# Tail of the Strassen-style W product: the last product split into two column halves over two PSUM banks, with its evacuation and output DMAs split to match

A Trainium2 kernel in raw Bass, reviewed for correctness before it was run.

## The reference

~~~python
import numpy as np
import jax
import jax.numpy as jnp
def _softmax(x, axis=-1):
    return jax.nn.softmax(x, axis=axis)
def _gelu(x):
    return jax.nn.gelu(x, approximate=True)
def _silu(x):
    return jax.nn.silu(x)
def _sigmoid(x):
    return jax.nn.sigmoid(x)
def _layernorm(x, axis=-1, eps=1e-05):
    m = jnp.mean(x, axis=axis, keepdims=True)
    v = jnp.var(x, axis=axis, keepdims=True)
    return (x - m) / jnp.sqrt(v + eps)
def _scatter_add(tgt, idx, src, axis=0):
    return tgt.at[idx].add(src)
def _segment_sum(src, seg, n):
    return jax.ops.segment_sum(src, seg, n)
kernel_name = 'mk_gnn_preln_d2_gnn_r8_d3d61d'
def setup_inputs(seed: int=0):
    np.random.seed(seed)
    _w = jnp.asarray
    def _rec_inputs():
        import jax
        import jax.numpy as jnp
        _gk = jax.random.key(seed)
        x = 0.5 + 0.2886 * jax.random.normal(jax.random.fold_in(_gk, 1), (1250, 1024), jnp.float32)
        src = jax.random.randint(jax.random.fold_in(_gk, 2), (20000,), 0, 1250, jnp.int32)
        dst = jax.random.randint(jax.random.fold_in(_gk, 3), (20000,), 0, 1250, jnp.int32)
        _o = jnp.argsort(dst, stable=True)
        src = src[_o]
        dst = dst[_o]
        edge_weight = jax.random.uniform(jax.random.fold_in(_gk, 12), (20000,), jnp.float32, 0.0, 0.999998)
        return (x, src, dst, edge_weight)
    x, src, dst, edge_weight = _rec_inputs()
    def _L0_gnn_setup():
        import jax, jax.numpy as jnp
        import numpy as np
        N_NODES = 6250
        N_EDGES = 100000
        IN_SIZE = 1024
        EMB = 500
        key = jax.random.key(seed)
        ks = jax.random.split(key, 9)
        x = jax.random.uniform(ks[0], (N_NODES, IN_SIZE), dtype=jnp.float32)
        edge_index = jax.random.randint(ks[1], (2, N_EDGES), 0, N_NODES, dtype=jnp.int32)
        edge_weight = jax.random.uniform(ks[2], (N_EDGES,), dtype=jnp.float32)
        s = 0.05
        wenc = jax.random.normal(ks[3], (EMB, IN_SIZE), dtype=jnp.float32) * s
        benc = jax.random.normal(ks[4], (EMB,), dtype=jnp.float32) * s
        wdec = jax.random.normal(ks[5], (IN_SIZE, EMB), dtype=jnp.float32) * s
        bdec = jax.random.normal(ks[6], (IN_SIZE,), dtype=jnp.float32) * s
        conv_weight = jax.random.normal(ks[7], (EMB, EMB), dtype=jnp.float32) * 0.1
        lin_weight = jax.random.normal(ks[8], (EMB, EMB), dtype=jnp.float32) * 0.1 + jnp.eye(EMB, dtype=jnp.float32)
        return {'x': x, 'edge_index': edge_index, 'edge_weight': edge_weight, 'wenc': wenc, 'benc': benc, 'wdec': wdec, 'bdec': bdec, 'conv_weight': conv_weight, 'lin_weight': lin_weight}
    _L0_gnn_all = _L0_gnn_setup()
    _L0_gnn_in = {k: v for k, v in _L0_gnn_all.items() if k in ('wenc', 'benc', 'wdec', 'bdec', 'conv_weight', 'lin_weight')}
    del _L0_gnn_all
    def _L1_gnn_setup():
        import jax, jax.numpy as jnp
        import numpy as np
        N = 2500
        E = 40000
        D_IN = 1024
        D_OUT = 1024
        key = jax.random.key(seed)
        k1, k2, k3, k4 = jax.random.split(key, 4)
        x = jax.random.normal(k1, (N, D_IN), dtype=jnp.float32)
        edge_index = jax.random.randint(k2, (2, E), 0, N, dtype=jnp.int64)
        W = jax.random.normal(k3, (D_OUT, D_IN), dtype=jnp.float32) * (1.0 / np.sqrt(D_IN))
        b = jax.random.normal(k4, (D_OUT,), dtype=jnp.float32) * 0.01
        return {'x': x, 'edge_index': edge_index, 'W': W, 'b': b}
    _L1_gnn_all = _L1_gnn_setup()
    _L1_gnn_in = {k: v for k, v in _L1_gnn_all.items() if k in ('W', 'b')}
    del _L1_gnn_all
    return {'x': x, 'src': src, 'dst': dst, 'edge_weight': edge_weight, 'L0_gnn_wenc': _L0_gnn_in['wenc'], 'L0_gnn_benc': _L0_gnn_in['benc'], 'L0_gnn_wdec': _L0_gnn_in['wdec'], 'L0_gnn_bdec': _L0_gnn_in['bdec'], 'L0_gnn_conv_weight': _L0_gnn_in['conv_weight'], 'L0_gnn_lin_weight': _L0_gnn_in['lin_weight'], 'L1_gnn_W': _L1_gnn_in['W'], 'L1_gnn_b': _L1_gnn_in['b']}
def reference(x, src, dst, edge_weight, L0_gnn_wenc, L0_gnn_benc, L0_gnn_wdec, L0_gnn_bdec, L0_gnn_conv_weight, L0_gnn_lin_weight, L1_gnn_W, L1_gnn_b):
    import jax
    import jax.numpy as jnp
    def _L0_gnn_ref(x, edge_index, edge_weight, wenc, benc, wdec, bdec, conv_weight, lin_weight):
        import jax, jax.numpy as jnp
        import numpy as np
        N_NODES = 6250
        N_EDGES = 100000
        IN_SIZE = 1024
        EMB = 500
        h = jax.nn.sigmoid(x @ wenc.T + benc)
        h2 = h @ conv_weight
        src, dst = (edge_index[0], edge_index[1])
        msgs = h2[src] * edge_weight[:, None]
        agg = jax.ops.segment_sum(msgs, dst, num_segments=x.shape[0])
        hout = agg + h @ lin_weight.T
        p = hout @ wdec.T + bdec
        return p
    def _L1_gnn_ref(x, edge_index, W, b):
        import jax, jax.numpy as jnp
        import numpy as np
        N = 2500
        E = 40000
        D_IN = 1024
        D_OUT = 1024
        num_nodes = x.shape[0]
        self_idx = jnp.arange(num_nodes, dtype=edge_index.dtype)
        ei = jnp.concatenate([edge_index, jnp.stack([self_idx, self_idx], axis=0)], axis=1)
        row, col = (ei[0], ei[1])
        h = jnp.einsum('nd,od->no', x, W) + b
        deg = jnp.zeros((num_nodes,), dtype=h.dtype).at[row].add(1.0)
        deg_inv_sqrt = deg ** (-0.5)
        norm = deg_inv_sqrt[row] * deg_inv_sqrt[col]
        msg = norm[:, None] * h[col]
        out = jax.ops.segment_sum(msg, row, num_segments=num_nodes)
        return out
    edge_index = jnp.stack([src, dst])
    h = jnp.maximum(_layernorm(x, axis=-1), 0.0)
    x = x + _L0_gnn_ref(h, edge_index, edge_weight, L0_gnn_wenc, L0_gnn_benc, L0_gnn_wdec, L0_gnn_bdec, L0_gnn_conv_weight, L0_gnn_lin_weight)
    h = jnp.maximum(_layernorm(x, axis=-1), 0.0)
    x = x + _L1_gnn_ref(h, edge_index, L1_gnn_W, L1_gnn_b)
    return x
_drawn_inputs = setup_inputs
def setup_inputs(seed=0):
    import zlib
    import numpy as np
    out = dict(_drawn_inputs(seed))
    spreads = {}
    factors = {'L0_gnn_benc': 2.943, 'L0_gnn_bdec': 8.0, 'L1_gnn_b': 64.0}
    for name, (base, spread) in spreads.items():
        noise = np.random.default_rng([zlib.crc32(name.encode()), seed]).standard_normal(out[name].shape)
        drawn = base * np.exp(spread * noise) if base else spread * noise
        out[name] = jnp.asarray(drawn.astype(out[name].dtype))
    for name, factor in factors.items():
        out[name] = (out[name] * factor).astype(out[name].dtype)
    return out
~~~

## The kernel before

This version passed the check below.

Parts that the change does not touch are left out, as marked.

~~~python
from contextlib import ExitStack
import concourse.bass as bass
from concourse import mybir
ALU = mybir.AluOpType
ACT = mybir.ActivationFunctionType
AX = mybir.AxisListType.X
F32 = mybir.dt.float32
F32R = mybir.dt.float32r
F16 = mybir.dt.float16
BF16 = mybir.dt.bfloat16
I32 = mybir.dt.int32
N = 1250
E = 20000
DIM = 1024
EMB = 500
PB = 125
NB = 10
FB = 4
KB = 8
NG = 5
GN = 250
NWIN = 250
WD = 5
WE = 128
STEP = 8
NSAMP = E // STEP
KEYS = WD * NB
GB = 2
BATCH = 4 * GB
HW = NWIN // 2 + 1
NBATCH = (NWIN + BATCH - 1) // BATCH
NU = NWIN // WD
EPS = 1e-5
GSCALE = 1024.0
MAGIC = 12582912.0
CH = E // PB
SCRATCH = 4096
NXN = 6
NHOT = 3
WARM = 60
BANKS = [(0, 0, 500), (1, 500, 1000), (2, 1000, 1250)]
SBUF0 = 4224
R1 = 5984
RA = R1 + 13120
A_SLOT = 10016
RC = RA + NG * A_SLOT
RH = RC + 25024
H_SLOT = 8000
RW = RH + NG * H_SLOT
RZ = RW + 32000
Z_SLOT = 16000
RN = RZ + 2 * Z_SLOT
RX = RN + 4064
RG = RW + NB * 4096
RB = RG + NB * 4096
REND = 225152
QUART = 8192
UNIT = 2016
RFREE = R1 + 7 * QUART
ORDER = (5, 2, 1, 6, 3, 4, 7)
TERMS = {5: ((0, 0, -1), (0, 1, 1)), 2: ((1, 0, 1), (1, 1, -1)), 1: ((0, 0, 1), (1, 1, 1)), 6: ((1, 1, 1),),
         3: ((0, 1, 1), (1, 1, 1)), 4: ((0, 0, 1), (1, 0, 1)), 7: ((0, 0, 1),)}
FINAL = ((3, 0, 1), (3, 1, 1), (4, 1, 0), (7, 0, 0))
# ... lines 64 to 87 left out
def build(nc, x, src, dst, ew, dst_s, sd_rows, w_rows, wenc, benc, conv, lin, wdec, W, b, out):
    ctx = ExitStack()
    def sem(name):
        return ctx.enter_context(nc.semaphore(name))
# ... lines 92 to 131 left out
    C = at("C", RC, [128, NB, N], F16)
# ... lines 133 to 180 left out
    RQ = RFREE + 3 * UNIT
# ... lines 182 to 184 left out
    B_OF = {5: "B22", 2: "B11", 1: "S1", 6: "S6", 3: "B12", 4: "B21", 7: "S7"}
# ... lines 186 to 207 left out
    ps_all = ctx.enter_context(nc.psum_tensor("ps", [128, 8, 512], F32))
    ps = [ps_all[:, i, :] for i in range(8)]
    rows_d = nc.dram_tensor("rows_scratch", (2, N), F32).ap()
    dinv_d = nc.dram_tensor("dinv_scratch", (1, N), F32).ap()
    x1_d = nc.dram_tensor("x1_scratch", (NB, PB, DIM), F32).ap()
    clo_d = nc.dram_tensor("clo_scratch", (NB, PB, NB * PB), F16).ap()
    SLOTS = [("enc", g, f) for g in range(NG) for f in range(FB)] + [("conv", k) for k in range(NB)]
    NE = NG * FB
    SPLIT = 4 * GN // WD // BATCH
# ... lines 217 to 228 left out
    V_SUMS = (0, 1, 2, 4)
# ... lines 230 to 241 left out
    SEQ = [("u", u, k) for u in range(NG) for k in range(KB)] + [("w", u, m) for u in range(NG) for m in ORDER]
    bank8 = {item: (2 + n) % 8 for n, item in enumerate(SEQ)}
    before8 = {item: SEQ[n - 8] if n >= 8 else None for n, item in enumerate(SEQ)}
    def turn_bank(k, h):
        return 5 - h if k in (1, 3) else 6 + h
    def agg_bank(g, fo):
        return (g * FB + fo) % 6
    def dec_bank(k, c):
        return (2 * k + c) % 6
    def one(n):
        return [(i,) for i in range(n)]
    GF = [(g, f) for g in range(NG) for f in range(FB)]
    KC = [(k, c) for k in range(NB) for c in range(2)]
    d_d5 = signal("d_d5", [()], 16)
    d_xn = [signal(f"d_xn{i}", [(k,) for k in range(i, NB, NXN)], 16) for i in range(NXN)]
    d_we = [signal(f"d_we{f}", [()], 16) for f in range(FB)]
    d_be = signal("d_be", [()], 16)
    d_gat = [signal(f"d_gat{i}", [()], 16) for i in range(4)]
    d_cv = signal("d_cv", [()], 16)
    d_lin = signal("d_lin", [()], 16)
    d_dinv = signal("d_dinv", [()], 16)
    d_drow = signal("d_drow", [()], 16)
    d_wd = signal("d_wd", [()], 16)
    d_x1 = [signal(f"d_x1_{k}", [("x",), ("away",), ("biased",)], 16) for k in range(NB)]
    d_bb = signal("d_bb", [()], 16)
    d_B = {name: signal(f"d_{name}", [()], 16) for name in ("B22", "B11", "B12", "B21")}
    d_out = signal("d_out", [(u, half, c, i) for u in range(NG) for _, half, c in FINAL for i in range(2)], 16)
    made_p = signal("made_p", [("identf0",), ("identf",), ("thr",), ("iota",)])
    made_v = signal("made_v", [("ones",), ("thr_half",), ("identh",), ("identb",), ("loops",)])
    d16_ok = signal("d16_ok", [()])
    spread = signal("spread", [()])
    counted = signal("counted", one(2))
    row_ok = signal("row_ok", one(2))
    x_seen = signal("x_seen", [(k,) for k in V_SUMS])
    sums_ok = signal("sums_ok", [(k, what) for k in range(NB) if k not in V_SUMS for what in ("mean", "var")])
    agg_ok = signal("agg_ok", [(k,) for k in V_SUMS])
    NORMS = [(0, 2), (2, 4), (4, 6), (6, 8), (8, 10)]
    norm_of = [n for n, (c0, c1) in enumerate(NORMS) for _ in range(c0, c1)]
    rstd_ok = signal("rstd_ok", one(len(NORMS)))
    norm_ok = signal("norm_ok", one(len(NORMS)))
    BH = [(k, h) for k in range(NB) for h in range(2)]
    relu_a = signal("relu_a", [(k, h) for k in range(NB) if k != 1 for h in range(2)])
    relu_v = signal("relu_v", [(1,)])
    z_turned = signal("z_turned", BH)
    zhi_ok = signal("zhi_ok", BH)
    zlo_ok = signal("zlo_ok", BH)
    whi_p = signal("whi_p", [(0,)])
    whi_a = signal("whi_a", [(f,) for f in range(1, FB)])
    wlo_ok = signal("wlo_ok", one(FB))
    enc_done = signal("enc_done", GF)
    hhi_ok = signal("hhi_ok", GF)
    hlo_ok = signal("hlo_ok", GF)
    one_row = signal("one_row", one(4))
    key_ok = signal("key_ok", [("s",), ("key",), ("got",), ("w",)])
    key_turn = signal("key_turn", one(2))
    edge_ok = signal("edge_ok", [()])
    parts_ok = signal("parts_ok", [()])
# ... lines 299 to 322 left out
    dinv_ok = signal("dinv_ok", [()])
    va_ok = signal("va_ok", one(NB))
    turn_keys = [(g, fo, n) for (g, fo), t in turns.items() for n in range(len(t))] + [("d", 0), ("d", 1)]
    turned = signal("turned", turn_keys)
    ct_ok = signal("ct_ok", turn_keys)
    wdhi_ok = signal("wdhi_ok", one(FB))
    wdlo_ok = signal("wdlo_ok", one(FB))
    dec_done = signal("dec_done", KC)
    x1_ok = signal("x1_ok", KC)
    ve_ok = signal("ve_ok", one(NB))
    sqk_ok = signal("sqk_ok", one(NB))
    nb2_ok = signal("nb2_ok", one(NB))
    ghi_ok = signal("ghi_ok", one(NB))
    t32_ok = signal("t32_ok", KC)
    glo_p = signal("glo_p", [(k, c) for k in range(NB - 1) for c in range(2)])
    glo_v = signal("glo_v", [(NB - 1, c) for c in range(2)])
    u_done = signal("u_done", [e[1:] for e in SEQ if e[0] == "u"])
    u_put = signal("u_put", [e[1:] for e in SEQ if e[0] == "u"])
    bias_ok = signal("bias_ok", one(NB))
    Bsum_ok = signal("Bsum_ok", [(m,) for m in (1, 6, 7, 3, 4)])
    Bhi_ok = signal("Bhi_ok", [(m,) for m in ORDER])
    Blo_ok = signal("Blo_ok", [(m,) for m in ORDER])
    W_SEQ = [e[1:] for e in SEQ if e[0] == "w"]
    S_ok = signal("S_ok", [(u, m) for u in range(NG) for m in (5, 2, 1, 6, 7)])
    Shi_ok = signal("Shi_ok", W_SEQ)
    Slo_ok = signal("Slo_ok", W_SEQ)
    w_done = signal("w_done", W_SEQ)
    term_ok = signal("term_ok", [(u, m, n) for u, m in W_SEQ for n in range(len(TERMS[m]))])
    def last_term(u, m):
        return term_ok.at(u, m, len(TERMS[m]) - 1)
    g_made = signal("g_made", one(2))
    g_in = signal("g_in", one(3), 16)
    g_full, g_empty = sem("g_full"), sem("g_empty")
    g_sums = signal("g_sums", [(k, what) for k in range(NB) for what in ("sum", "turn0", "turn1")])
    g_take = signal("g_take", [(k, what) for k in range(NB) for what in ("lo", "turn0", "turn1")])
    g_put = signal("g_put", one(NB), 16)
    g_dq = signal("g_dq", [()])
    clt_in = [signal(f"clt_in{i}", [("v", k) for k in range(i, NB, 2)] + [("u", u) for u in range(NG)], 16)
              for i in range(2)]
    clt_used = signal("clt_used", [("v", k) for k in range(NB)] + [("u", u) for u in range(NG)])
    vs, As, gs = Steps(sem("vector_step")), Steps(sem("scalar_step")), Steps(sem("general_step"))
    def sync(q):
        def load_xn(k):
            q.dma_start(xn[k % NXN][:, :], x[k]).then_inc(*d_xn[k % NXN].up(k))
        def load_we(f):
            q.dma_start(we32[f][:, :, :], wenc[f]).then_inc(*d_we[f].up())
        q.dma_start(d5[0:5, :], dst_s).then_inc(*d_d5.up())
        load_xn(0)
        load_xn(1)
        load_we(0)
# ... lines 373 to 405 left out
        q.dma_start(dinv_row[0:PB, :], dinv_d.to_broadcast([PB, N])).then_inc(*d_drow.up())
        q.wait_ge(*agg_done.at(1, FB - 1))
        q.dma_start(wd32[:, :, :], wdec).then_inc(*d_wd.up())
        q.wait_ge(*agg_done.at(NG - 1, FB - 1))
        for k in range(NB):
            q.dma_start(x1[:, k, :], x[k]).then_inc(*d_x1[k].up("x"))
# ... lines 412 to 415 left out
        with q.If(general > 0):
            for k in range(NB):
                if k >= 2:
                    q.wait_ge(*clt_used.at("v", k - 2))
                load_clt(k % 2, "v", k)
        q.wait_ge(*dec_done.at(NB - 1, 1))
        q.wait_ge(*glo_p.at(NB - 2, 1))
        q.wait_ge(*glo_v.at(NB - 1, 1))
        for name, load in d_B.items():
            q.dma_start(B32[name][:, :, :], W[int(name[1]) - 1, int(name[2]) - 1]).then_inc(*load.up())
        for k in range(NB):
            q.wait_ge(*bias_ok.at(k))
            q.dma_start(x1_d[k], x1[0:PB, k, :]).then_inc(*d_x1[k].up("away"))
        with q.If(general > 0):
            for u in range(NG):
                for i in range(2):
                    q.wait_ge(*(clt_used.at("u", u - 1) if u else clt_used.at("v", NB - 1)))
                    load_clt(i, "u", u)
        q.wait_ge(*u_done.at(NG - 1, KB - 1))
        for k in range(NB):
            q.wait_ge(*d_x1[k].at("away"))
            q.dma_start(x1b[0:PB, k, :], x1_d[k]).then_inc(*d_x1[k].up("biased"))
        for u in range(NG):
            for m, half, c in FINAL:
                k, cs = 2 * u + half, slice(512 * c, 512 * c + 512)
                q.wait_ge(*term_ok.at(u, m, [t[:2] for t in TERMS[m]].index((half, c))))
                for i, (r0, r1) in enumerate(((0, 120), (120, PB))):
                    q.dma_start(out[k * PB + r0:k * PB + r1, cs], x1b[r0:r1, k, cs]).then_inc(*d_out.up(u, half, c, i))
        q.wait_ge(*d_out.at(NG - 1, 0, 0, 1))
    def gpsimd(p):
        p.memset(identf[:, :], 0.0).then_inc(*made_p.up("identf0"))
        p.wait_ge(*made_p.at("identf0"))
        p.affine_select(out=identf[:, :], in_=identf[:, :], compare_op=ALU.not_equal, fill=1.0, base=0,
                        pattern=[[-1, 128]], channel_multiplier=1).then_inc(*made_p.up("identf"))
        p.iota(thr[:, :], [[WD * HW, 2]], base=0, channel_multiplier=WD,
               allow_small_or_imprecise_dtypes=True).then_inc(*made_p.up("thr"))
        for g in range(NG - 1):
            p.memset(f32(hhi[g][:, 0, :]), 1.0).then_inc(*one_row.up(g))
        p.wait_ge(*d16_ok.at())
        p.iota(iota_s[:, :, :], [[1, 128], [0, GB]], base=0, channel_multiplier=0,
               allow_small_or_imprecise_dtypes=True).then_inc(*made_p.up("iota"))
        def gather(t):
            p.wait_ge(*row_ok.at(t))
            where = bass.IndirectOffsetOnAxis(ap=row_i[0:HW, t:t + 1], axis=0)
            p.indirect_dma_start(sdw[0:HW, t].rearrange("p a e -> p (a e)"), None, sd_rows, where
                                 ).then_inc(*d_gat[2 * t].up())
            p.indirect_dma_start(ww[0:HW, t, :], None, w_rows, where).then_inc(*d_gat[2 * t + 1].up())
        p.wait_ge(*relu_v.at(1))
        p.wait_ge(*d_we[0].at())
        p.tensor_copy(wehi[0][:, :, :], we32[0][:, :, :]).then_inc(*whi_p.up(0))
# ... lines 466 to 481 left out
        for k in range(NB):
            d_ap = C[0:PB, k, k * PB:(k + 1) * PB]
            p.tensor_tensor(d_ap, d_ap, loops[0:PB, 0:PB], ALU.add).then_inc(*diagC.up(k))
        for k in range(NB - 1):
            for c in range(2):
# ... lines 487 to 492 left out
        def row_sum(u, m):
            one_of, other, op = {5: ((0, 0), (0, 1), ALU.add), 2: ((1, 0), (1, 1), ALU.add), 1: ((0, 0), (1, 1), ALU.add),
                                 6: ((1, 0), (0, 0), ALU.subtract), 7: ((0, 1), (1, 1), ALU.subtract)}[m]
            if u:
                p.wait_ge(*w_done.at(u - 1, m))
            p.tensor_tensor(S32[m][:, :, :], quarter(u, *one_of), quarter(u, *other), op).then_inc(*S_ok.up(u, m))
        def row_lo(u, m):
            i = {3: 0, 4: 1}.get(m)
            of = S32[m][:, :, :] if i is None else quarter(u, i, i)
            o_ap = Slo[m][:, :, :] if i is None else Ulo[u][:, 4 * i:4 * i + 4, i * PB:i * PB + PB]
            p.wait_ge(*Shi_ok.at(u, m))
            p.tensor_tensor(o_ap, of, f32(Shi[W_SEQ.index((u, m)) % 6][:, :, :]), ALU.subtract).then_inc(*Slo_ok.up(u, m))
        p.wait_ge(*Blo_ok.at(3))
        p.wait_ge(*bias_ok.at(NB - 1))
        for u in range(NG):
# ... lines 508 to 511 left out
            if u == 0:
                row_lo(u, 2)
                p.wait_ge(*u_done.at(NG - 1, KB - 1))
                row_sum(u, 1)
                row_sum(u, 6)
# ... lines 517 to 524 left out
    def scalar(a):
# ... lines 526 to 643 left out
        def split_A(g, s0):
# ... lines 645 to 648 left out
            if g >= 2:
                a.wait_ge(*agg_done.at(g - 2, FB - 1))
            a.activation(Ahi[g % 2][0:PB, s0:s0 + 5, :], A32[g][0:PB, s0:s0 + 5, :], ACT.Copy).then_inc(*ahi_ok.up(g, s0))
        def agg_evac(g, fo):
            if (g, fo) == (0, 0):
                a.wait_ge(*one_row0.at())
            a.wait_ge(*agg_done.at(g, fo))
            a.activation(ouhi[g][0:PB, fo, :], ps[agg_bank(g, fo)][0:PB, 0:GN], ACT.Copy).then_inc(*ouhi_ok.up(g, fo))
        def degree(k):
# ... lines 658 to 662 left out
        def turn_put(g, fo, n, k, js):
            bank = 6 + n
            put = ps[bank][0:PB, :].bitcast(F16).rearrange("p (j c) -> p j c", c=128)[:, :, 0:PB]
            m, j0, j1 = len(js), js[0], js[-1] + 1
            a.wait_ge(*turned.at(g, fo, n))
            a.activation(C[0:PB, j0:j1, k * PB:(k + 1) * PB], put[:, 0:m], ACT.Copy)
            a.activation(C[0:PB, k, j0 * PB:j1 * PB].rearrange("p (j c) -> p j c", j=m), put[:, m:2 * m], ACT.Copy
# ... lines 670 to 689 left out
        for half in range(2):
            a.wait_ge(*turned.at("d", half))
            for i in range(5):
                k = 5 * half + i
                ins = a.activation(C[0:PB, k, k * PB:(k + 1) * PB],
                                   ps[6 + half][0:PB, :].bitcast(F16)[:, i * 128:i * 128 + PB], ACT.Copy)
            ins.then_inc(*ct_ok.up("d", half))
        def norm2_root(k):
            a.wait_ge(*ve_ok.at(k))
# ... lines 699 to 713 left out
        def u_evac(u):
            for k in range(KB):
                a.wait_ge(*u_done.at(u, k))
                a.activation(U32[u][:, k, :], ps[bank8["u", u, k]][:, 0:GN], ACT.Copy).then_inc(*u_put.up(u, k))
        def W_hi(m):
            if m in (2, 5):
# ... lines 720 to 722 left out
            if ORDER.index(m) < 5:
                for k in range(2 * ORDER.index(m), 2 * ORDER.index(m) + 2):
                    a.wait_ge(*d_x1[k].at("away"))
            a.activation(Bhi[m][:, :, :], B32[B_OF[m]][:, :, :], ACT.Copy).then_inc(*Bhi_ok.up(m))
        def row_hi(u, m):
            n = W_SEQ.index((u, m))
            if n >= 6:
                a.wait_ge(*w_done.at(*W_SEQ[n - 6]))
            if m in (3, 4):
                i = m - 3
                a.wait_ge(*u_put.at(u, KB - 1))
                of = U32[u][:, 4 * i:4 * i + 4, i * PB:i * PB + PB]
            else:
                a.wait_ge(*S_ok.at(u, m))
                of = S32[m][:, :, :]
            a.activation(Shi[n % 6][:, :, :], of, ACT.Copy).then_inc(*Shi_ok.up(u, m))
        for u in range(NG):
            u_evac(u)
            if u == 1:
                for m in (5, 2, 1):
                    W_hi(m)
            if u == 2:
                W_hi(6)
                W_hi(3)
            if u == 3:
                row_hi(0, 5)
                row_hi(0, 2)
        row_hi(0, 1)
        W_hi(4)
        row_hi(0, 6)
        W_hi(7)
        for n, (u, m) in enumerate(W_SEQ):
            if n >= 4:
                row_hi(u, m)
    def vector(v):
        v.memset(onesf[:, :], 1.0).then_inc(*made_v.up("ones"))
        v.memset(col["degx"][:, :], 0.0)
        v.memset(col["vx"][:, :], 0.0).then_inc(*vs.up())
        zeros = vs.now()
        v.wait_ge(*made_p.at("thr"))
        v.tensor_scalar(thr_half[:, :], thr[:, :], 0.5, None, ALU.subtract).then_inc(*made_v.up("thr_half"))
        v.wait_ge(*made_p.at("identf"))
        v.tensor_copy(identh[:, :], identf[:, :]).then_inc(*made_v.up("identh"))
        v.tensor_copy(identb[:, :], identf[:, :]).then_inc(*made_v.up("identb"))
        v.tensor_copy(loops[:, :], identf[:, :]).then_inc(*made_v.up("loops"))
        def norm_stats(k):
            t = xn[k % NXN]
            v.wait_ge(*d_xn[k % NXN].at(k))
            v.bn_stats(stats[0:PB, k, 0, :], t[0:PB, 0:512])
            v.bn_stats(stats[0:PB, k, 1, :], t[0:PB, 512:1024]).then_inc(*x_seen.up(k))
            v.wait_ge(*x_seen.at(k))
            v.bn_aggr(mv[0:PB, k, :], stats[0:PB, k].rearrange("p a s -> p (a s)")).then_inc(*agg_ok.up(k))
        def find_windows(t):
            v.wait_ge(*counted.at(t))
            v.tensor_scalar(cnt[0:HW, t:t + 1], cnt[0:HW, t:t + 1], 0.5, NSAMP / 2 - 1.0, ALU.mult, ALU.add).then_inc(*vs.up())
            v.wait_ge(*vs.now())
            v.tensor_scalar(row_i[0:HW, t:t + 1], cnt[0:HW, t:t + 1], 0.0, None, ALU.max).then_inc(*row_ok.up(t))
        def with_eps(c0, c1, scale=1.0):
            return v.tensor_scalar(col["ve"][0:PB, c0:c1], mv[0:PB, c0:c1, 1], scale, EPS, ALU.mult, ALU.add)
        def norm_step(n):
            c0, c1 = NORMS[n]
            cs = slice(c0, c1)
            var, d = col["ve"][0:PB, cs], col["rstd"][0:PB, cs]
            y, t, t2 = (col[name][0:PB, cs] for name in ("ry", "rt", "rt2"))
            for k in range(c0, c1):
                v.wait_ge(*(agg_ok.at(k) if k in V_SUMS else sums_ok.at(k, "var")))
# ... lines 789 to 795 left out
            v.wait_ge(*vs.now())
            v.tensor_scalar(y.bitcast(I32), var.bitcast(I32), -0.5, float(0x5F3759DF), ALU.mult, ALU.add).then_inc(*vs.up())
            for new in (y, y, d):
                v.wait_ge(*vs.now())
# ... lines 800 to 805 left out
            v.wait_ge(*rstd_ok.at(n))
            v.scalar_tensor_tensor(col["nb"][0:PB, cs], mv[0:PB, cs, 0], -1.0, d, ALU.mult, ALU.mult).then_inc(*norm_ok.up(n))
        def z_lo(k):
            g, i = divmod(k, 2)
# ... lines 810 to 848 left out
        def edge_keys():
            src_i = sdw[0:HW, :, 0, :]
            K = [k[0:HW] for k in kf]
            v.wait_ge(*d_gat[0].at())
            v.wait_ge(*d_gat[2].at())
            v.tensor_scalar(K[1], src_i, 1.0 / PB, -0.496, ALU.mult, ALU.add).then_inc(*vs.up())
            scaled = vs.now()
            v.tensor_copy(K[0], src_i)
            v.wait_ge(*scaled)
            v.tensor_scalar(K[3], K[1], MAGIC, None, ALU.add).then_inc(*vs.up())
            rounded = vs.now()
            for t in range(2):
# ... lines 861 to 863 left out
            v.wait_ge(*vs.now())
            v.scalar_tensor_tensor(kb[0:HW, 0], K[1], -float(PB), K[0], ALU.mult, ALU.add).then_inc(*key_ok.up("s"))
            v.tensor_tensor(K[4], K[1], K[2], ALU.add).then_inc(*vs.up())
            v.wait_ge(*vs.now())
            v.tensor_copy(kb[0:HW, 1], K[4]).then_inc(*key_ok.up("key"))
# ... lines 869 to 871 left out
            v.wait_ge(*vs.now())
            v.tensor_reduce(got[0:HW, :], K[5].rearrange("p a e -> p (a e)"), AX, ALU.add).then_inc(*key_ok.up("got"))
        def edge_weights():
            K = [k[0:HW] for k in kf]
# ... lines 876 to 946 left out
        with v.If(general > 0):
# ... lines 948 to 967 left out
            for k in range(NB):
# ... lines 969 to 991 left out
                v.wait_ge(*zeros)
                v.tensor_reduce(col["degx"][0:PB, k:k + 1], lo, AX, ALU.add).then_inc(*gs.up())
                for half in range(2):
                    view = ps[6 + half][0:PB, :].bitcast(F16).rearrange("p (j c) -> p j c", c=128)[:, :, 0:PB]
                    v.wait_ge(*g_sums.at(k, f"turn{half}"))
                    if k:
                        v.wait_ge(*g_put.at(k - 1))
                    v.tensor_copy(g_clt[0:PB, 5 * half:5 * half + 5, :], view[:, 0:5, :]).then_inc(*g_take.up(k, f"turn{half}"))
            v.wait_ge(*g_put.at(NB - 1))
            v.wait_ge(*g_take.at(NB - 1, "turn1"))
# ... lines 1002 to 1018 left out
        for g in range(NG):
            for fo in range(FB):
# ... lines 1021 to 1023 left out
                if g == 0:
                    for k in range(fo * 4 + 1, min(NB, fo * 4 + 4), 2):
                        v.wait_ge(*diagC.at(k))
                        v.tensor_reduce(col["deg"][0:PB, k:k + 1], C[0:PB, k, :], AX, ALU.add).then_inc(*deg_v.up(k))
                if g == 1:
                    if fo == 0:
# ... lines 1030 to 1038 left out
            if g == 0:
                y, t, t2, deg = (col[name][0:PB, :] for name in ("ry", "rt", "rt2", "dr"))
                v.wait_ge(*deg_a.at(NB - 2))
                v.wait_ge(*deg_v.at(NB - 1))
                v.tensor_tensor(deg, col["deg"][0:PB, :], col["degx"][0:PB, :], ALU.add).then_inc(*dr_ok.up())
                v.wait_ge(*sq_ok.at())
                v.reciprocal(y, col["sq"][0:PB, :]).then_inc(*vs.up())
# ... lines 1046 to 1049 left out
                v.wait_ge(*vs.now())
                v.tensor_scalar(t, t2, -0.5, 1.5, ALU.mult, ALU.add).then_inc(*vs.up())
                v.wait_ge(*vs.now())
                v.tensor_tensor(col["dinv"][0:PB, :], t, y, ALU.mult).then_inc(*dinv_ok.up())
                v.wait_ge(*dinv_ok.at())
                v.tensor_scalar(col["dsc"][0:PB, :], col["dinv"][0:PB, :], 1.0 / GSCALE, None, ALU.mult).then_inc(*vs.up())
        dsc_ready = vs.now()
        with v.If(general > 0):
# ... lines 1058 to 1075 left out
        v.wait_ge(*va_ok.at(NB - 1))
        v.tensor_tensor(col["vx"][0:PB, :], col["va"][0:PB, :], col["vx"][0:PB, :], ALU.add).then_inc(*vs.up())
        v.wait_ge(*vs.now())
        v.tensor_tensor(col["vb"][0:PB, :], col["vx"][0:PB, :], col["dinv"][0:PB, :], ALU.mult).then_inc(*vs.up())
        vb_ready = vs.now()
        def residual(k, c):
            r = x1[0:PB, k, 512 * c:512 * c + 512]
            v.wait_ge(*d_x1[k].at("x"))
            v.wait_ge(*dec_done.at(k, c))
            v.tensor_tensor(r, r, ps[dec_bank(k, c)][0:PB, 0:512], ALU.add).then_inc(*x1_ok.up(k, c))
        def norm2_stats(k, c):
            v.wait_ge(*x1_ok.at(k, c))
            return v.bn_stats(stats[0:PB, k, c, :], x1[0:PB, k, 512 * c:512 * c + 512])
        def norm2_step(k, n):
# ... lines 1090 to 1100 left out
            if n == 3:
                v.tensor_scalar(t, t2, -0.5, 1.5, ALU.mult, ALU.add).then_inc(*vs.up())
            if n == 4:
                v.tensor_tensor(r, t, y, ALU.mult).then_inc(*vs.up())
# ... lines 1105 to 1141 left out
        for k in range(NB):
            v.wait_ge(*(glo_p.at(k, 1) if k < NB - 1 else glo_v.at(k, 1)))
            v.scalar_tensor_tensor(x1[0:PB, k, :], bb[0:PB, :], col["vb"][0:PB, k:k + 1], x1[0:PB, k, :], ALU.mult, ALU.add
                                   ).then_inc(*bias_ok.up(k))
        v.tensor_scalar(col["dr"][0:PB, :], col["dsc"][0:PB, :], -1.0, None, ALU.mult).then_inc(*vs.up())
        minus_ready = vs.now()
        def W_sum(m, o, one_of, other, op):
            v.tensor_tensor(B32[o][:, :, :], B32[one_of][:, :, :], B32[other][:, :, :], op).then_inc(*Bsum_ok.up(m))
        def W_lo(m):
            v.wait_ge(*Bhi_ok.at(m))
            v.tensor_tensor(Blo[m][:, :, :], B32[B_OF[m]][:, :, :], f32(Bhi[m][:, :, :]), ALU.subtract
                            ).then_inc(*Blo_ok.up(m))
        v.wait_ge(*d_B["B22"].at())
        v.wait_ge(*d_B["B11"].at())
        W_sum(1, "S1", "B11", "B22", ALU.add)
        v.wait_ge(*d_B["B12"].at())
        W_sum(6, "S6", "B11", "B12", ALU.add)
        v.wait_ge(*d_B["B21"].at())
        W_sum(7, "S7", "B21", "B22", ALU.add)
        W_sum(3, "B12", "B12", "B22", ALU.subtract)
        W_sum(4, "B21", "B21", "B11", ALU.subtract)
        for m in (5, 2, 1, 6, 3):
            W_lo(m)
        last_of = {}
        v.wait_ge(*minus_ready)
        for u, m in W_SEQ:
            v.wait_ge(*w_done.at(u, m))
            for n, (half, c, sign) in enumerate(TERMS[m]):
                k = 2 * u + half
                r = x1b[0:PB, k, 512 * c:512 * c + 512]
                scale = col["dsc" if sign > 0 else "dr"][0:PB, k:k + 1]
                if (k, c) in last_of:
                    v.wait_ge(*last_of[k, c])
                else:
                    v.wait_ge(*d_x1[k].at("biased"))
                v.scalar_tensor_tensor(r, ps[bank8["w", u, m]][0:PB, 0:512], scale, r, ALU.mult, ALU.add
                                       ).then_inc(*term_ok.up(u, m, n))
                last_of[k, c] = term_ok.at(u, m, n)
            if u == 0 and m in (5, 2):
                W_lo({5: 4, 2: 7}[m])
    def tensor(t):
        def mm(o_ap, lhsT, rhs, start, stop):
            return t.matmul(o_ap, lhsT, rhs, start=start, stop=stop)
        def mm_loaded(o_ap, lhsT, rhs, stop):
            return t.add_instruction(mybir.InstMatmult(
                name=nc.get_next_instruction_name(), engine=mybir.EngineType.PE,
                ins=[t.lower_ap(rhs), t.lower_ap(lhsT, for_matmul_weights=True)], outs=[t.lower_ap(o_ap)],
                start_tensor_calc=False, stop_tensor_calc=stop, tile_size=(128, 128), tile_position=(0, 0), ldweights=False))
        def turn_z(k):
            if k == 1:
                t.wait_ge(*counted.at(1))
                t.wait_ge(*relu_v.at(1))
            for h in range(2):
                if k != 1:
                    t.wait_ge(*relu_a.at(k, h))
                if k > 1:
                    t.wait_ge(*zlo_ok.at({2: 0, 3: 1, 4: 2}.get(k, k - 1), h))
                for j in range(4):
                    c = (4 * h + j) * 128
                    ins = t.transpose(ps[turn_bank(k, h)][:, j * PB:j * PB + PB], xn[k % NXN][0:PB, c:c + 128],
                                      identf[0:PB, 0:PB])
                ins.then_inc(*z_turned.up(k, h))
        def share(n, of, ws):
            return ws[len(ws) * n // of:len(ws) * (n + 1) // of]
        def slot_bank(s):
            if s >= 3:
# ... lines 1208 to 1247 left out
        def conv_block(s, ws):
# ... lines 1249 to 1254 left out
            for j in range(FB):
                L, H = hlo[g][0:PB, j, n0:n0 + PB], hhi[g][0:PB, j, n0:n0 + PB]
# ... lines 1257 to 1321 left out
        def count_again():
# ... lines 1323 to 1326 left out
            for k in range(NB):
# ... lines 1328 to 1347 left out
                for half in range(2):
                    view = ps[6 + half][0:PB, :].bitcast(F16).rearrange("p (j c) -> p j c", c=128)[:, :, 0:PB]
                    for j in range(5):
                        ins = t.transpose(view[:, j, :], g_clo[0:PB, 5 * half + j, :], identh[0:PB, 0:PB])
                    ins.then_inc(*g_sums.up(k, f"turn{half}"))
        def agg_lin(g, fo):
            n = g * FB + fo
# ... lines 1355 to 1363 left out
            for j in range(FB):
                H, L = hhi[g][0:PB, j, :], hlo[g][0:PB, j, :]
# ... lines 1366 to 1370 left out
        def agg_edges(g, fo):
            o_ap, fs = ps[agg_bank(g, fo)][0:PB, 0:GN], slice(fo * PB, fo * PB + PB)
            for k in range(NB):
# ... lines 1374 to 1380 left out
                ins = mm(o_ap, lo, Ahi[g % 2][0:PB, k, :], False, k == NB - 1)
            ins.then_inc(*agg_done.up(g, fo))
        def bank_of_turn(event, n):
            same = [e for e in turn_keys[:turn_keys.index(event)] if e[-1] == n]
# ... lines 1385 to 1387 left out
        def aggregate():
            for g in range(NG):
                for fo in range(FB):
                    agg_lin(g, fo)
                for fo in range(FB):
                    agg_edges(g, fo)
                    for n, (k, js) in enumerate(turns.get((g, fo), ())):
# ... lines 1395 to 1398 left out
                        for i, j in enumerate(js):
                            t.transpose(view[:, i * 128:i * 128 + PB], C[0:PB, k, j * PB:(j + 1) * PB], identh[0:PB, 0:PB])
                            ins = t.transpose(view[:, (m + i) * 128:(m + i) * 128 + PB], C[0:PB, j, k * PB:(k + 1) * PB],
                                              identh[0:PB, 0:PB])
                        ins.then_inc(*turned.up(g, fo, n))
            for half in range(2):
                view = bank_of_turn(("d", half), half)
                for i in range(5):
                    k = 5 * half + i
                    ins = t.transpose(view[:, i * 128:i * 128 + PB], C[0:PB, k, k * PB:(k + 1) * PB], identh[0:PB, 0:PB])
                ins.then_inc(*turned.up("d", half))
        def degrees_extra():
            t.wait_ge(*g_dq.at())
# ... lines 1412 to 1417 left out
        def decode():
            for k in range(NB):
                for c in range(2):
# ... lines 1421 to 1425 left out
                    for j in range(FB):
                        K = PB + 1 if j == 0 else PB
                        H, L = ouhi[g][0:K, j, ns], oulo[g][0:PB, j, ns]
# ... lines 1429 to 1436 left out
                        ins = mm(o_ap, L, wdhi[0:PB, j, cs], False, j == FB - 1)
                    ins.then_inc(*dec_done.up(k, c))
        def bank_of(item):
            b4, bank = before8[item], bank8[item]
            if b4 is None:
                t.wait_ge(*(ct_ok.at("d", bank - 6) if bank >= 6 else x1_ok.at(*KC[18 + bank if bank < 2 else 12 + bank])))
            else:
                t.wait_ge(*(u_put.at(*b4[1:]) if b4[0] == "u" else last_term(*b4[1:])))
            return ps[bank]
        def u_mm(k, bank, u, d):
            o_ap, ct = bank[:, 0:GN], C[0:PB, d, u * GN:(u + 1) * GN]
            ks = slice(k * 128, (k + 1) * 128)
# ... lines 1449 to 1453 left out
            return mm(o_ap, glo[d][0:PB, ks], ct, False, d == NB - 1)
        def u_extra(u, ks, banks):
            for i in range(2):
                t.wait_ge(*clt_in[i].at("u", u))
# ... lines 1458 to 1465 left out
        def u_group(u, extra):
            if u == 0:
                for ks in (range(0, 6), range(6, 8)):
# ... lines 1469 to 1474 left out
                    for k in ks:
                        u_mm(k, banks[k], u, NB - 1).then_inc(*u_done.up(u, k))
                return
            for k in range(KB):
                bank = bank_of(("u", u, k))
                for d in range(NB - 1):
                    u_mm(k, bank, u, d)
                if extra:
                    u_extra(u, [k], {k: bank})
                u_mm(k, bank, u, NB - 1).then_inc(*u_done.up(u, k))
        def w_product(u, m):
            o_ap = bank_of(("w", u, m))[0:PB, 0:512]
            H = Shi[W_SEQ.index((u, m)) % 6]
            i = {3: 0, 4: 1}.get(m)
            L = Slo[m] if i is None else Ulo[u][:, 4 * i:4 * i + 4, i * PB:i * PB + PB]
            t.wait_ge(*Shi_ok.at(u, m))
            if u == 0:
                t.wait_ge(*Bhi_ok.at(m))
            for j in range(4):
                mm(o_ap, H[:, j, :], Bhi[m][:, j, :], j == 0, False)
            if u == 0:
                t.wait_ge(*Blo_ok.at(m))
            for j in range(4):
                mm(o_ap, H[:, j, :], Blo[m][:, j, :], False, False)
            t.wait_ge(*Slo_ok.at(u, m))
            for j in range(4):
                ins = mm(o_ap, L[:, j, :], Bhi[m][:, j, :], False, j == 3)
            ins.then_inc(*w_done.up(u, m))
        def u_and_w(extra):
            for u in range(NG):
                u_group(u, extra)
            for u, m in W_SEQ:
                w_product(u, m)
        def second_half(extra):
            aggregate()
            if extra:
                degrees_extra()
            decode()
            t.wait_ge(*ct_ok.at("d", 1))
            u_and_w(extra)
        with t.If(general == 0):
            second_half(False)
        for done in (agg_done, turned, dec_done, u_done, w_done):
            done.n = 0
        with t.Else():
            count_again()
            second_half(True)
    with nc.Block() as block:
        @block.sync
        def _(eng):
            sync(eng)
        @block.gpsimd
        def _(eng):
            gpsimd(eng)
        @block.scalar
        def _(eng):
            scalar(eng)
        @block.vector
        def _(eng):
            vector(eng)
        @block.tensor
        def _(eng):
            tensor(eng)
    ctx.close()
_INS = ("x", "src", "dst", "ew", "dst_s", "sd_rows", "w_rows", "wenc", "benc", "conv", "lin", "wdec", "W", "b")
# ... lines 1540 to 1570 left out
def kernel(**inputs):
# ... lines 1572 to 1576 left out
    for name, a in _layout(**inputs).items():
        arrays[f"in_{name}_dram"] = a
        args.append(nc.dram_tensor(f"in_{name}_dram", a.shape, _mybir.dt.from_np(a.dtype), kind="ExternalInput").ap())
    out = nc.dram_tensor("out_0_dram", (N, DIM), F32, kind="ExternalOutput").ap()
# ... lines 1581 to 1584 left out
~~~

## The change

The last product, `(u, m) = (4, 7)`, feeds only output block `k = 8`, columns 0 to 511, and everything after it is exposed tail. The change computes it as two 256-column halves in two PSUM banks, so that the Vector engine can add the first half and its DMA can leave while the tensor engine works on the second. The five leftover rows of each half go out on the Scalar queue beside the 120-row DMA on the Sync queue. The generic loops stop one item early, and the end of the kernel waits for all the output DMAs.

~~~diff
--- before.py
+++ after.py
@@ -264,9 +264,10 @@
     d_wd = signal("d_wd", [()], 16)
     d_x1 = [signal(f"d_x1_{k}", [("x",), ("away",), ("biased",)], 16) for k in range(NB)]
     d_bb = signal("d_bb", [()], 16)
     d_B = {name: signal(f"d_{name}", [()], 16) for name in ("B22", "B11", "B12", "B21")}
-    d_out = signal("d_out", [(u, half, c, i) for u in range(NG) for _, half, c in FINAL for i in range(2)], 16)
+    d_out = signal("d_out", [(u, half, c, i) for u in range(NG) for m, half, c in FINAL if (u, m) != (NG - 1, ORDER[-1])
+                               for i in range(2)], 16)
     made_p = signal("made_p", [("identf0",), ("identf",), ("thr",), ("iota",)])
     made_v = signal("made_v", [("ones",), ("thr_half",), ("identh",), ("identb",), ("loops",)])
     d16_ok = signal("d16_ok", [()])
     spread = signal("spread", [()])
@@ -347,8 +348,14 @@
     Shi_ok = signal("Shi_ok", W_SEQ)
     Slo_ok = signal("Slo_ok", W_SEQ)
     w_done = signal("w_done", W_SEQ)
     term_ok = signal("term_ok", [(u, m, n) for u, m in W_SEQ for n in range(len(TERMS[m]))])
+    LAST = W_SEQ[-1]
+    half_done = signal("half_done", [()])
+    half_ok = signal("half_ok", one(2))
+    d_first = signal("d_first", [()], 16)
+    d_end = signal("d_end", [()], 16)
+    d_side = signal("d_side", one(2), 16)
     def last_term(u, m):
         return term_ok.at(u, m, len(TERMS[m]) - 1)
     g_made = signal("g_made", one(2))
     g_in = signal("g_in", one(3), 16)
@@ -437,12 +444,22 @@
             q.dma_start(x1b[0:PB, k, :], x1_d[k]).then_inc(*d_x1[k].up("biased"))
         for u in range(NG):
             for m, half, c in FINAL:
                 k, cs = 2 * u + half, slice(512 * c, 512 * c + 512)
+                if (u, m) == LAST:
+                    break
                 q.wait_ge(*term_ok.at(u, m, [t[:2] for t in TERMS[m]].index((half, c))))
                 for i, (r0, r1) in enumerate(((0, 120), (120, PB))):
                     q.dma_start(out[k * PB + r0:k * PB + r1, cs], x1b[r0:r1, k, cs]).then_inc(*d_out.up(u, half, c, i))
-        q.wait_ge(*d_out.at(NG - 1, 0, 0, 1))
+        k = 2 * (NG - 1)
+        q.wait_ge(*half_ok.at(0))
+        q.dma_start(out[k * PB:k * PB + 120, 0:256], x1b[0:120, k, 0:256]).then_inc(*d_first.up())
+        q.wait_ge(*half_ok.at(1))
+        q.dma_start(out[k * PB:k * PB + 120, 256:512], x1b[0:120, k, 256:512]).then_inc(*d_end.up())
+        q.wait_ge(*d_out.at(NG - 1, 1, 0, 1))
+        q.wait_ge(*d_first.at())
+        q.wait_ge(*d_side.at(1))
+        q.wait_ge(*d_end.at())
     def gpsimd(p):
         p.memset(identf[:, :], 0.0).then_inc(*made_p.up("identf0"))
         p.wait_ge(*made_p.at("identf0"))
         p.affine_select(out=identf[:, :], in_=identf[:, :], compare_op=ALU.not_equal, fill=1.0, base=0,
@@ -753,8 +770,13 @@
         W_hi(7)
         for n, (u, m) in enumerate(W_SEQ):
             if n >= 4:
                 row_hi(u, m)
+        k = 2 * (NG - 1)
+        for i in range(2):
+            cs = slice(256 * i, 256 * i + 256)
+            a.wait_ge(*half_ok.at(i))
+            a.dma_start(out[k * PB + 120:(k + 1) * PB, cs], x1b[120:PB, k, cs]).then_inc(*d_side.up(i))
     def vector(v):
         v.memset(onesf[:, :], 1.0).then_inc(*made_v.up("ones"))
         v.memset(col["degx"][:, :], 0.0)
         v.memset(col["vx"][:, :], 0.0).then_inc(*vs.up())
@@ -1163,9 +1185,9 @@
         for m in (5, 2, 1, 6, 3):
             W_lo(m)
         last_of = {}
         v.wait_ge(*minus_ready)
-        for u, m in W_SEQ:
+        for u, m in W_SEQ[:-1]:
             v.wait_ge(*w_done.at(u, m))
             for n, (half, c, sign) in enumerate(TERMS[m]):
                 k = 2 * u + half
                 r = x1b[0:PB, k, 512 * c:512 * c + 512]
@@ -1178,8 +1200,15 @@
                                        ).then_inc(*term_ok.up(u, m, n))
                 last_of[k, c] = term_ok.at(u, m, n)
             if u == 0 and m in (5, 2):
                 W_lo({5: 4, 2: 7}[m])
+        k = 2 * (NG - 1)
+        v.wait_ge(*last_of[k, 0])
+        for i, done in enumerate((half_done.at(), w_done.at(*LAST))):
+            r = x1b[0:PB, k, 256 * i:256 * i + 256]
+            v.wait_ge(*done)
+            v.scalar_tensor_tensor(r, ps[(bank8[("w", *LAST)] + i) % 8][0:PB, 256 * i:256 * i + 256], col["dsc"][0:PB, k:k + 1], r,
+                                   ALU.mult, ALU.add).then_inc(*half_ok.up(i))
     def tensor(t):
         def mm(o_ap, lhsT, rhs, start, stop):
             return t.matmul(o_ap, lhsT, rhs, start=start, stop=stop)
         def mm_loaded(o_ap, lhsT, rhs, stop):
@@ -1499,13 +1528,28 @@
             t.wait_ge(*Slo_ok.at(u, m))
             for j in range(4):
                 ins = mm(o_ap, L[:, j, :], Bhi[m][:, j, :], False, j == 3)
             ins.then_inc(*w_done.up(u, m))
+        def last_product(u, m):
+            H, L = Shi[W_SEQ.index((u, m)) % 6], Slo[m]
+            n = len(SEQ) - 1
+            banks = [bank_of(("w", u, m)), ps[(bank8["w", u, m] + 1) % 8]]
+            t.wait_ge(*last_term(*SEQ[n - 7][1:]))
+            t.wait_ge(*Shi_ok.at(u, m))
+            t.wait_ge(*Slo_ok.at(u, m))
+            for i, done in enumerate((half_done, w_done)):
+                cs, bank = slice(256 * i, 256 * i + 256), banks[i]
+                for j in range(4):
+                    mm(bank[0:PB, cs], H[:, j, :], Bhi[m][:, j, cs], j == 0, False)
+                    mm(bank[0:PB, cs], H[:, j, :], Blo[m][:, j, cs], False, False)
+                    ins = mm(bank[0:PB, cs], L[:, j, :], Bhi[m][:, j, cs], False, j == 3)
+                ins.then_inc(*(done.up() if i == 0 else done.up(u, m)))
         def u_and_w(extra):
             for u in range(NG):
                 u_group(u, extra)
-            for u, m in W_SEQ:
+            for u, m in W_SEQ[:-1]:
                 w_product(u, m)
+            last_product(*LAST)
         def second_half(extra):
             aggregate()
             if extra:
                 degrees_extra()
@@ -1513,9 +1557,9 @@
             t.wait_ge(*ct_ok.at("d", 1))
             u_and_w(extra)
         with t.If(general == 0):
             second_half(False)
-        for done in (agg_done, turned, dec_done, u_done, w_done):
+        for done in (agg_done, turned, dec_done, u_done, w_done, half_done):
             done.n = 0
         with t.Else():
             count_again()
             second_half(True)
~~~

## The check

The check is the build for the chip, then a run in the instruction-level simulator with its race detector on. The run must end, and the outputs must be finite and agree with the reference within bounds. The ways it can end:

A. it passes
B. a data race: two accesses to the same memory (SBUF, PSUM or DRAM) that nothing orders, a PSUM bank conflict among them
C. a semaphore race: a wait that different increments can meet, or an increment or clear that is not ordered with a wait and can change what the wait sees
D. deadlock or hang: instructions wait on each other for ever, whether the build finds the cycle, the simulator stops, or the run times out
E. NaN or inf turns up in an output or on the way
F. wrong values: finite, but they differ from the reference by more than the check allows
G. a read of memory that was never written or still holds another tile's data, or an access out of bounds
H. the build refuses the kernel: no space, an operand or instruction that the hardware rules do not allow, or a check of the builder such as low-precision accumulation
I. the chip stops the program with an error

## The review, before the run

**PSUM banks (most at risk).** `SEQ` has 40 u items and 35 w items. `LAST` is (4, 7) at n = 74, so its bank is (2 + 74) % 8 = 4 and the second half uses bank 5.
- Bank 4 was last used by n = 66, which is (3, 4). `bank_of` waits for that item's last term.
- Bank 5 was last used by n = 67, since 69 % 8 = 5. That is (3, 7), and `t.wait_ge(*last_term(*SEQ[n - 7][1:]))` names exactly SEQ[67].
- Items 68 to 74 use banks 6, 7, 0, 1, 2, 3, 4, so nothing else holds bank 5.
- Vector reads bank 4, columns 0:256, while the tensor engine writes bank 5, columns 256:512. These are different banks, so there is no collision.
- The reader's `(bank8[("w", *LAST)] + i) % 8` and its column slice match the writer's `banks[i]` and `cs`.

**Accumulation.** Each bank holds one group of 12 matmuls. Only the `H`·`Bhi` matmul at j = 0 starts it, and it is issued first. Per the Trainium skill's PSUM page, a start clears written-bits over its whole bank. Two halves in one bank would still be sequential here, and in two banks the question does not arise. Only the columns written are read.

**Operands of `last_product`.** m = 7 is not 3 or 4, so `Slo[m]` is the right low part. `Shi_ok` and `Slo_ok` are both waited for. `Bhi[7]` and `Blo[7]` were waited for by the same engine in `w_product(0, 7)`. Waiting for `Slo_ok` earlier makes no cycle: `row_sum(4, 7)` needs w_done(3, 7), and `row_hi(4, 7)` needs w_done of W_SEQ[28] = (4, 5).

**Vector.** The loop now ends at (4, 4). `last_of[8, 0]` is then `term_ok.at(4, 4, 0)`, the last write of `x1b[:, 8, 0:512]`, and it is waited for. `TERMS[7]` has sign +1, so `dsc` is right, and `minus_ready` follows its write. The two halves touch disjoint columns.

**Semaphore counts.**
- `half_done` reaches 1 and Vector waits for 1. Its trace counter is reset between the If and Else branches with the others.
- `w_done.up(4, 7)` remains the 35th increment, after the 34 of `W_SEQ[:-1]`.
- `half_ok` goes 1 then 2, from in-order Vector instructions. Sync and Scalar both wait on it and nothing clears it.
- `term_ok` never gets its key (4, 7, 0). Sync breaks at `LAST`, and `before8` reaches back only to SEQ[66], so no visible wait needs it.
- `d_out` has 38 DMAs, total 608. The final wait uses (4, 1, 0, 1), its last key, so it needs every increment.
- `d_side` is waited for at 32 of 32. `d_first` and `d_end` have 16 each.
- Partial totals of `d_out` and `d_side` are never waited on, which the Trainium skill's DMA page warns about.

**Output DMAs.** Sync writes rows 1000:1120 and Scalar rows 1120:1125, each for columns 0:256 and 256:512. Together they cover what the removed pair covered. Each DMA waits for the matching `half_ok`, while Vector's second half writes other columns of `x1b`. Earlier code already sent one column half while Vector updated the other. Sync waits for all groups before it ends, the Scalar queue's included.

**Deadlock.** The final chain is tensor, then Vector, then Sync and Scalar. No earlier step waits on either end.

**Numerics, shapes and dtypes.** The same twelve products per column are summed in another order in fp32. Moving width 256 and an output starting 1 KiB into a bank are legal. Dtypes are as before.

**Least trust.** The Scalar-queue DMA writes `out[1120:1125, 0:256]` while Sync's DMAs to columns 512:1024 of those rows may still be in flight on another queue. The bytes are disjoint, so only a detector using bounding ranges would object. The `signal` helper is also not shown; a check that every declared key is raised would catch the unused `term_ok` key.

Chances: A 0.89, B 0.03, C 0.02, D 0.01, E 0.005, F 0.015, G 0.01, H 0.015, I 0.005.

Forecast: A.

## The result

The version passed the check. It also gave the right result on a Trainium2 chip.

## An earlier try

An earlier version of this change failed with a data race:

~~~text
PsumBankConflict: PSUM bank conflict (core 0): DVE READ(ps) and the earlier PE WRITE(ps) both use PSUM bank 4, partitions 0-31, and nothing orders them: the earlier instruction is PE instruction #3918 and engine DVE is only synchronized with PE instructions through #3906. Two engines may not access one 2048-byte PSUM bank within the same 32-partition quadrant at the same time, reads included and whether or not their bytes overlap (here partitions 0-124 on PE and 0-124 on DVE): the bank is one single-ported RAM per partition and the hardware does not arbitrate. On trn2 the NEFF runs to completion and NRT reports TRAINIUM_NC_ERROR_TYPE_PSUM_COLLISION (NRT_EXEC_COMPLETED_WITH_ERR, code 1004), a colliding read can return corrupted data and a colliding Activation or DVE write is mostly dropped; measured for every pairing of a PE write, an Activation read or write and a DVE read or write in one block, clean across quadrants and across banks. Order the two with a semaphore wait, or put them on different banks. (neuron-cc's scheduler fences such pairs, in a pass concourse does not run; Tile serializes the accesses to each PSUM bank.)
[cut]
~~~

From that version to this one:

~~~diff
--- before.py
+++ after.py
@@ -1200,19 +1200,19 @@
                                        ).then_inc(*term_ok.up(u, m, n))
                 last_of[k, c] = term_ok.at(u, m, n)
             if u == 0 and m in (5, 2):
                 W_lo({5: 4, 2: 7}[m])
         k = 2 * (NG - 1)
         v.wait_ge(*last_of[k, 0])
         for i, done in enumerate((half_done.at(), w_done.at(*LAST))):
             r = x1b[0:PB, k, 256 * i:256 * i + 256]
             v.wait_ge(*done)
-            v.scalar_tensor_tensor(r, ps[bank8[("w", *LAST)]][0:PB, 256 * i:256 * i + 256], col["dsc"][0:PB, k:k + 1], r,
+            v.scalar_tensor_tensor(r, ps[(bank8[("w", *LAST)] + i) % 8][0:PB, 256 * i:256 * i + 256], col["dsc"][0:PB, k:k + 1], r,
                                    ALU.mult, ALU.add).then_inc(*half_ok.up(i))
     def tensor(t):
         def mm(o_ap, lhsT, rhs, start, stop):
             return t.matmul(o_ap, lhsT, rhs, start=start, stop=stop)
         def mm_loaded(o_ap, lhsT, rhs, stop):
             return t.add_instruction(mybir.InstMatmult(
                 name=nc.get_next_instruction_name(), engine=mybir.EngineType.PE,
                 ins=[t.lower_ap(rhs), t.lower_ap(lhsT, for_matmul_weights=True)], outs=[t.lower_ap(o_ap)],
                 start_tensor_calc=False, stop_tensor_calc=stop, tile_size=(128, 128), tile_position=(0, 0), ldweights=False))
@@ -1525,23 +1525,25 @@
                 t.wait_ge(*Blo_ok.at(m))
             for j in range(4):
                 mm(o_ap, H[:, j, :], Blo[m][:, j, :], False, False)
             t.wait_ge(*Slo_ok.at(u, m))
             for j in range(4):
                 ins = mm(o_ap, L[:, j, :], Bhi[m][:, j, :], False, j == 3)
             ins.then_inc(*w_done.up(u, m))
         def last_product(u, m):
             H, L = Shi[W_SEQ.index((u, m)) % 6], Slo[m]
-            bank = bank_of(("w", u, m))
+            n = len(SEQ) - 1
+            banks = [bank_of(("w", u, m)), ps[(bank8["w", u, m] + 1) % 8]]
+            t.wait_ge(*last_term(*SEQ[n - 7][1:]))
             t.wait_ge(*Shi_ok.at(u, m))
             t.wait_ge(*Slo_ok.at(u, m))
             for i, done in enumerate((half_done, w_done)):
-                cs = slice(256 * i, 256 * i + 256)
+                cs, bank = slice(256 * i, 256 * i + 256), banks[i]
                 for j in range(4):
                     mm(bank[0:PB, cs], H[:, j, :], Bhi[m][:, j, cs], j == 0, False)
                     mm(bank[0:PB, cs], H[:, j, :], Blo[m][:, j, cs], False, False)
                     ins = mm(bank[0:PB, cs], L[:, j, :], Bhi[m][:, j, cs], False, j == 3)
                 ins.then_inc(*(done.up() if i == 0 else done.up(u, m)))
         def u_and_w(extra):
             for u in range(NG):
                 u_group(u, extra)
             for u, m in W_SEQ[:-1]:
~~~

## Which parts matter

Each of these was run through the same check:

- the change without its part at lines 268 to 268 (from `d_out = signal("d_out", [(u, half, c, i) for u in range(NG) for _, hal`) of the kernel before: passed the check

## Why

**The bank pair decides it, and a run shows it.** The earlier try put both halves of the last product in one bank: the tensor engine used `bank = bank_of(("w", u, m))` for both, and Vector read `ps[bank8[("w", *LAST)]]` for both. It failed with "DVE READ(ps) and the earlier PE WRITE(ps) both use PSUM bank 4". `half_done` tells Vector that the first 12 matmuls are finished, but nothing holds the tensor engine back from the next 12. In one bank these write columns 256:512 while Vector reads columns 0:256, and the rule goes by bank and quadrant, not by bytes.

The message says Vector is synchronized through PE #3906 and conflicts with #3918. That gap of 12 fits the 12 matmuls of one half.

The passing version writes the halves to `banks = [bank_of(("w", u, m)), ps[(bank8["w", u, m] + 1) % 8]]`, and Vector reads `ps[(bank8[("w", *LAST)] + i) % 8]`. `SEQ` has 40 + 35 = 75 items, so the last is n = 74 and its banks are 76 % 8 = 4 and 5. Vector reads bank 4 while the tensor engine fills bank 5, and it reads bank 5 only after `w_done.at(*LAST)`, the final matmul.

**Reuse of the second bank.** `bank_of` waits only for the old reader of bank 4, which is `SEQ[66]` = (3, 4). Bank 5 last held `SEQ[67]` = (3, 7), and `t.wait_ge(*last_term(*SEQ[n - 7][1:]))` names that item. With n - 8 the wait would repeat `bank_of`'s. No other line shown orders the tensor engine after Vector's read for (3, 7): the gpsimd and Scalar steps for (4, 7) wait on `w_done`, not on `term_ok`. That slip was not run.

**Values.** Each bank gets one group of 12 matmuls, and only `H`·`Bhi` at j = 0 starts it. `Slo_ok` now has to come before the third matmul of the first half, because `L` enters at j = 0; the line stands above the loop. `TERMS[7]` is `((0, 0, 1),)`, so one term with `dsc` is complete. Its predecessor on the same block is waited for by `v.wait_ge(*last_of[k, 0])`, which is `term_ok.at(4, 4, 0)`.

**Output.** `half_ok` reaches 1 after columns 0:256 and 2 after columns 256:512. Sync and Scalar wait for the matching count before each DMA, so a DMA reads columns that Vector no longer writes. Waiting for `half_ok.at(0)` before the second DMA would let it read `x1b` during the second update (not run).

**Counts.** `d_out` gets 38 increments of 16. The key waited for at the end, (4, 1, 0, 1), is reached at 608 in either form that was run, because the dropped keys came last in the list. The version with the old `d_out` list passed, so the shortened list is bookkeeping. The passing version itself declares `term_ok` key (4, 7, 0) and never raises it, so unraised keys at the end of a list are tolerated.

**Two traces of the tail.** `second_half` is traced once in the If and once in the Else. `half_done` joined the list whose `n` is reset between them. The effect of leaving it out was not run, and the helper's code is not printed.

**Not settled.** Nothing above shows whether the check took the `general > 0` branch, whether the n - 7 wait is needed on its own, or how much time the split saves.

## On a chip

The chip run gave the right result, so correctness on that run is shown; the simulator pass left the gain in speed open, and nothing shown measures it. By the Trainium skill's page on PSUM, a bank collision is raised only when two accesses overlap in time, so the clean order between Vector and the tensor engine rests on the race detector and the code, not on one clean chip run.

## The review in hindsight

The forecast of A was right. The step that decided it was working out the banks with numbers: n = 74 gives banks 4 and 5, bank 5 was last held by `SEQ[67]`, and the new wait names exactly that item. The line "These are different banks, so there is no collision" closes the very conflict on which the earlier try failed.

One sentence is right but easy to misread. In the accumulation paragraph, "Two halves in one bank would still be sequential here" holds for the matmuls among themselves, but it could be read as saying that one bank would have served. The earlier try shows it would not, because Vector reads the first half while the second is being written. The review's bank paragraph covers that read, and it is why there are two banks.

The least-trust doubts came out harmless: the detector accepted the disjoint bytes of `out` on two queues, and the unraised `term_ok` key did not stop the build. The run with the longer `d_out` list points the same way about unraised keys.

## What to carry to other kernels

When a product is split so that one engine can drain the first part while the tensor engine computes the second, give the parts separate PSUM banks: disjoint columns of one bank still conflict. A bank borrowed outside the usual rotation must be ordered after its last reader, by a wait of its own where no other wait covers it, so count the rotation back with real numbers. Check that writer and reader apply the same bank offset and the same column slice.
